# A change to a kernel

A Trainium2 kernel in raw Bass for eight cores. Each change is traced through the code before it is run; then its result is given, and at the end why.

## The inputs

From the reference program:

~~~python
kernel_name = 'mk_seq_preln_d1_jaxref_1024_73b811'
def setup_inputs(seed: int = 0):
    np.random.seed(seed)
    _w = jnp.asarray
    def _L0_attn_setup():
        import jax, jax.numpy as jnp
        import numpy as np
        B, S, D = (2, 2048, 1024)
        H, DH = (16, 64)
        WINDOW = 128
        key = jax.random.key(seed)
        k1, k2, k3 = jax.random.split(key, 3)
        x = jax.random.normal(k1, (B, S, D), dtype=jnp.float32)
        w_qkv = jax.random.normal(k2, (D, 3 * D), dtype=jnp.float32) * (1.0 / np.sqrt(D))
        w_out = jax.random.normal(k3, (D, D), dtype=jnp.float32) * (1.0 / np.sqrt(D))
        return {'x': x, 'w_qkv': w_qkv, 'w_out': w_out}
    _L0_attn_in = _L0_attn_setup()
    def _L0_ffn_setup():
        import jax, jax.numpy as jnp
        import numpy as np
        QB = 127.0
        EPS = 1e-05
        def _ste(x, q):
            return x + jax.lax.stop_gradient(q - x)
        def bitlinear(x, W, b):
            w_scale = jnp.clip(jnp.mean(jnp.abs(W)), EPS, None)
            Wq = _ste(W, jnp.clip(jnp.round(W / w_scale), -1.0, 1.0) * w_scale)
            x_scale = jnp.clip(jnp.max(jnp.abs(x), axis=-1, keepdims=True), EPS, None)
            xq = _ste(x, jnp.clip(jnp.round(x * (QB / x_scale)), -QB - 1.0, QB) * (x_scale / QB))
            return jnp.einsum('bnd,hd->bnh', xq, Wq) + b
        key = jax.random.key(seed)
        k0, k1, k2 = jax.random.split(key, 3)
        B, N, D = (8, 4096, 1024)
        H = int(D * 4.0)
        x = jax.random.normal(k0, (B, N, D), dtype=jnp.float32)
        W1 = jax.random.normal(k1, (H, D), dtype=jnp.float32) * 0.02
        b1 = jnp.zeros((H,), dtype=jnp.float32)
        W2 = jax.random.normal(k2, (D, H), dtype=jnp.float32) * 0.02
        b2 = jnp.zeros((D,), dtype=jnp.float32)
        return {'x': x, 'W1': W1, 'b1': b1, 'W2': W2, 'b2': b2}
    _L0_ffn_in = _L0_ffn_setup()
    _d = {
        "L0_attn_x": _L0_attn_in["x"],
        "L0_attn_w_qkv": _L0_attn_in["w_qkv"],
        "L0_attn_w_out": _L0_attn_in["w_out"],
        "L0_ffn_W1": _L0_ffn_in["W1"],
        "L0_ffn_b1": _L0_ffn_in["b1"],
        "L0_ffn_W2": _L0_ffn_in["W2"],
        "L0_ffn_b2": _L0_ffn_in["b2"],
    }
    _x0 = _d["L0_attn_x"]
    _d["L0_attn_x"] = jax.random.normal(jax.random.fold_in(jax.random.key(seed), 1), (16, 2048, 1024), dtype=_x0.dtype)
    del _x0
    return _d
~~~

## The kernel

This version passes the check below. Parts that the changes do not touch are left out, as marked.

~~~python
import numpy as np
import ml_dtypes
from contextlib import ExitStack
import concourse.bass as bass
import concourse.mybir as mybir
from concourse.bass_utils import run_bass_kernel_spmd
F32 = mybir.dt.float32
BF16 = mybir.dt.bfloat16
F16 = mybir.dt.float16
F8 = mybir.dt.float8e4
AF = mybir.ActivationFunctionType
ALU = mybir.AluOpType
AX = mybir.AxisListType
B, S, D = 16, 2048, 1024
NCORES = 8
SEQ_PC = B // NCORES
T = 128
TPS = S // T
DC = D // 128
HN, DH = 16, 64
HF = 4096
NEG = -1.0e9
RND = 1536.0
RNW = 192.0
BIG = 3.0e38
_SB_BASE = 16640
_SB_TOP = 229376
class Counts:
    def __init__(self):
        self.now = {}
        self.value = {}
        self.handle = {}
    def mark(self, kind, *key, n=1, ring=None):
        name = kind if ring is None else "%s_%d" % (kind, ring)
        self.now[name] = self.now.get(name, 0) + n
        self.value[(kind,) + key] = (name, self.now[name])
        return self.handle.get(name), n
    def at(self, kind, *key):
        name, v = self.value.get((kind,) + key, (None, 0))
        return self.handle.get(name), v
class Lane:
    def __init__(self, eng):
        self.e = eng
        self.met = {}
    def wait_ge(self, sem, value):
        if sem is not None and value > self.met.get(sem.name, 0):
            self.e.wait_ge(sem, value)
            self.met[sem.name] = value
    def hold(self, ins, sem, value):
        if sem is not None and value > self.met.get(sem.name, 0):
            ins._wait_ge(sem, value)
            self.met[sem.name] = value
        return ins
class Blank:
    def then_inc(self, sem, n):
        return self
    def op(self, *a, **k):
        return self
# ... lines 59 to 62 left out
def _plan(nt):
# ... lines 64 to 66 left out
    for i in range(28):
        tasks.append(("q1", i))
        tasks.append(("a2", i + 4))
    tasks += [("q1", i) for i in range(28, 32)]
    tasks += [("q2", i) for i in range(32)]
# ... lines 72 to 74 left out
    for j in range(7, nstep):
# ... lines 76 to 80 left out
        for _ in range(k):
            if n < ntask:
                at_step[j].append(n)
                n += 1
    assert n == ntask
    assert max(j for j in range(nstep) if at_step[j]) <= nstep - 10
    return tasks, at_step
def _build(nt):
    ntok = nt * T
# ... lines 90 to 93 left out
    x_d = nc.dram_tensor("xc", [ntok, D], F32, kind="ExternalInput").ap()
    wqkv_d = nc.dram_tensor("wqkv", [D, 3 * D], F32, kind="ExternalInput").ap()
    wout_d = nc.dram_tensor("wout", [D, D], F32, kind="ExternalInput").ap()
    w1_d = nc.dram_tensor("w1t", [D, HF], F32, kind="ExternalInput").ap()
    w2_d = nc.dram_tensor("w2t", [HF, D], F32, kind="ExternalInput").ap()
    b1_d = nc.dram_tensor("b1", [HF], F32, kind="ExternalInput").ap()
    b2_d = nc.dram_tensor("b2", [D], F32, kind="ExternalInput").ap()
    identb_d = nc.dram_tensor("identb", [128, 128], BF16, kind="ExternalInput").ap()
    masks_d = nc.dram_tensor("masks", [128, 384], F32, kind="ExternalInput").ap()
    y_d = nc.dram_tensor("y", [ntok, D], F32, kind="ExternalOutput").ap()
    x1_d = nc.dram_tensor("x1sp", [ntok, D], F32, kind="Internal").ap()
    cur = [_SB_BASE]
    def sb(name, n, dt, at=None):
        o = cur[0] if at is None else at
        o = (o + 31) & ~31
        h = nc._state.alloc_sbuf_tensor_at(name, [128, n], dt, offset=o)
        if at is None:
            cur[0] = o + n * mybir.dt.size(dt)
        return h.ap()
    identb = sb("identb", 128, BF16)
    masks = sb("masks", 384, F32)
# ... lines 115 to 141 left out
    kT = sb("kT", 3 * D, BF16)
    vh = [sb("vh%d" % i, D, BF16) for i in range(3)]
    msc_at = (cur[0] + 31) & ~31
    msc = [sb("msc%d" % i, D, F32) for i in range(2)]
    probs = [sb("probs%d" % i, D, BF16) for i in range(2)]
    PT_at = (cur[0] + 31) & ~31
    PT = [sb("PT%d" % i, D, BF16) for i in range(2)]
# ... lines 149 to 177 left out
    HT = [sb("HT%d" % i, 2 * D, BF16, at=qT_at + i * 4096) for i in range(4)]
    SX = [sb("SX%d" % i, 2 * D, BF16, at=msc_at + i * 4096) for i in range(3)]
# ... lines 180 to 183 left out
    def xo(t):
        return x1f[t % 2] if t >= nt - 2 else x1o[t % 2]
    tasks, at_step = _plan(nt)
    ntask = len(tasks)
    number = {k: n for n, k in enumerate(tasks)}
    step_of = {n: j for j in range(nstep) for n in at_step[j]}
    sum_step = {step_of[31] + 1: 0, step_of[91] + 1: 1}
    def slot(n):
        return n % 6 if n < 96 else n % 2
    before_in_slot = {}
    newest = {}
    for n in range(ntask):
        before_in_slot[n] = newest.get(slot(n))
        newest[slot(n)] = n
    rounded = [n for n in range(ntask) if tasks[n][0][0] == "q"]
    before_in_tern = {n: rounded[i - 2] for i, n in enumerate(rounded) if i >= 2}
    def task_src(n):
        kind, i = tasks[n]
        if kind in ("a1", "q1"):
            return w1_d[(i // 4) * 128:(i // 4 + 1) * 128,
                        (i % 4) * D:(i % 4 + 1) * D]
        return w2_d[i * 128:(i + 1) * 128, :]
    def is_q(n):
        return tasks[n][0][0] == "q"
    def pt_on_act(j):
        t, c = j // 4, j % 4
        return (c == 2 and any(is_q(n) for n in at_step[j])) or (t == lt and c < 2)
    bank_users = [("xlnT", 0), ("xlnT", 1), ("PT", 0)]
    for j in range(1, nstep):
        if j == 2:
            bank_users.append(("xlnT", 2))
        bank_users.append(("PT", j))
        if j - 1 in sum_step:
            bank_users.append(("ws0", sum_step[j - 1]))
    bank_users.append(("attnT", lt))
    tbank = {k: i % 2 for i, k in enumerate(bank_users)}
    tfreed = {k: bank_users[i - 2] for i, k in enumerate(bank_users) if i >= 2}
    pieces = []
    for g in range(3):
        for c in range(DC):
            pieces.append((wqkv_d[c * 128:(c + 1) * 128, g * D:(g + 1) * D],
                           wqkv[:, c * 3 * D + g * D:c * 3 * D + (g + 1) * D]))
    for c in range(DC):
        pieces.append((wout_d[c * 128:(c + 1) * 128, :],
                       wout[:, c * D:(c + 1) * D]))
    npc = len(pieces)
    def caster(i):
        if i >= 24 or (i >= 16 and i % 2):
            return "castG"
        return "castA" if i % 2 else "castV"
    def ubank(t, u):
        return (2, 3, 2, 3, 2, 3, 0, 1)[u] if t == 0 else u % 4
    MS = ("M4", "M3", "M1", "M2", "M5", "M6", "M7")
    INTO = {"M4": ((1, 0, 1), (0, 0, 1)), "M3": ((0, 1, 1), (1, 1, 1)),
# ... lines 238 to 240 left out
    NOUT = {}
# ... lines 242 to 244 left out
    USES = [("M3", "S1", "S6", "S5"), ("M5",), ("M2",),
            ("M4", "S1", "S7", "S2")]
    cnt = Counts()
    mark, at = cnt.mark, cnt.at
    with ExitStack() as ctx:
        def ps(name, n, dt):
            return ctx.enter_context(nc.psum_tensor(name, [128, n], dt)).ap()
# ... lines 252 to 258 left out
        def pe_program(pe):
            ffree = [None, None]
            ufree = [None] * 4
            def wait_key(key):
                if key is not None:
                    pe.wait_ge(*at(*key))
            def hold_key(m, key):
                if key is not None:
                    pe.hold(m, *at(*key))
            def x_pe(t):
                b = tbank["xlnT", t]
                pe.wait_ge(*at("const", "id"))
                for c in range(DC):
                    m = pe.e.transpose(out=tb[b][:, c * 128:(c + 1) * 128],
                                       in_=xln[:, c * 128:(c + 1) * 128],
                                       identity=identb)
                    if c == 0:
                        pe.hold(m, *at("xln", t))
                m.then_inc(*mark("X", t))
# ... lines 278 to 294 left out
            def v_pe_first(t):
                wait_key(ffree[0])
                wait_key(ffree[1])
                for c in range(DC):
                    pe.wait_ge(*at(caster(16 + c), 16 + c))
                    for half in range(2):
# ... lines 301 to 304 left out
                        if c == DC - 1:
                            m.then_inc(*mark("V", t, half))
                ffree[0] = ("vh", t, 0)
                ffree[1] = ("vh", t, 1)
            def v_pe(t, half):
                for c in range(DC):
                    o = c * 3 * D + 2 * D + half * 512
                    m = pe.e.matmul(out=fb[half],
                                    lhsT=xlnT[t % 2][:, c * 128:(c + 1) * 128],
                                    rhs=wqkv[:, o:o + 512],
                                    start=c == 0, stop=c == DC - 1)
                    if c == 0:
                        hold_key(m, ffree[half])
                m.then_inc(*mark("V", t, half))
                ffree[half] = ("vh", t, half)
            def keys_of(t, pr, lo):
                if t % TPS == 0:
                    return kT4[lo:lo + 64, t % 3, pr, :]
                s = t % 3
                if s == 0:
                    return kT4[lo:lo + 64, 0:3:2, pr, :]
                return kT4[lo:lo + 64, s - 1:s + 1, pr, :]
            def s_pe(j):
                t, c = j // 4, j % 4
                n = 128 if t % TPS == 0 else 256
                if j == 0:
                    pe.wait_ge(*at("kT", t, 0))
# ... lines 332 to 341 left out
                m.then_inc(*mark("S", j))
            def t_pe(j):
                nb = 1 if (j // 4) % TPS == 0 else 2
                b = tbank["PT", j]
                for hh in range(4):
                    for k in range(nb):
                        i = hh * 2 + k
                        m = pe.e.transpose(out=tb[b][:, i * 128:(i + 1) * 128],
                                           in_=probs[j % 2][:, i * 128:(i + 1) * 128],
                                           identity=identb)
                        if i == 0:
                            pe.hold(m, *at("EXP", j))
                m.then_inc(*mark("T", j))
            def av_pe(j):
                t, c = j // 4, j % 4
                if t % TPS == 0:
                    blocks = [t]
                elif t % 3 == 0:
                    blocks = [t, t - 1]
                else:
                    blocks = [t - 1, t]
                for hh in range(4):
                    h = 4 * c + hh
                    for k, bt in enumerate(blocks):
                        i = hh * 2 + k
                        m = pe.e.matmul(out=av[:, h * 64:(h + 1) * 64],
                                        lhsT=PT[j % 2][:, i * 128:(i + 1) * 128],
                                        rhs=vh[bt % 3][:, h * 64:(h + 1) * 64],
                                        start=k == 0, stop=k == len(blocks) - 1)
                        if hh == 0 and k == 0:
                            pe.hold(m, *at("PT", j))
                m.then_inc(*mark("AV", j))
            def o_pe(t, half, dst, free):
                pe.wait_ge(*at("attnT", t))
                if t == 0:
                    pe.wait_ge(*at("castG", 31))
                for c in range(DC):
                    o = c * D + half * 512
                    m = pe.e.matmul(out=dst, lhsT=attnT[:, c * 128:(c + 1) * 128],
                                    rhs=wout[:, o:o + 512],
                                    start=c == 0, stop=c == DC - 1)
                    if c == 0:
                        hold_key(m, free)
                m.then_inc(*mark("O", t, half))
            def at_pe(t):
                b = tbank["attnT", t]
                for c in range(DC):
                    m = pe.e.transpose(out=tb[b][:, c * 128:(c + 1) * 128],
                                       in_=attn[:, c * 128:(c + 1) * 128],
                                       identity=identb)
                    if c == 0:
                        pe.hold(m, *at("N", t, 1))
                m.then_inc(*mark("AT", t))
            def scale_pe(g):
                b = tbank["ws0", g]
                pe.wait_ge(*at("wsum", g))
                pe.e.matmul(out=tbf[b][:, 0:1], lhsT=ones,
                            rhs=wsc[:, 10 + g:11 + g], start=True,
                            stop=True).then_inc(*mark("WS", g))
            def w1_pe(t, u):
                b = ubank(t, u)
                pe.wait_ge(*at("xqT", t))
                for c in range(DC):
                    o = c * HF + u * 512
                    m = pe.e.matmul(out=ub[b], lhsT=xqT[t % 2][:, c * 128:(c + 1) * 128],
                                    rhs=W1q[:, o:o + 512],
                                    start=c == 0, stop=c == DC - 1)
                    if c == 0:
                        hold_key(m, ufree[b])
                m.then_inc(*mark("W1", t, u))
                ufree[b] = ("hb", t, u)
            def fill(t, c, h):
                if t == 0:
                    if c == 0:
                        v_pe(1, h)
                elif c == 2:
                    o_pe(t - 1, h, fb[h], ffree[h])
                    ffree[h] = ("R", t - 1, h)
                elif t < lt:
                    if c < 2:
                        qk_pe(t + 1, c, h)
                    else:
                        v_pe(t + 1, h)
                else:
                    u = {0: 0, 1: 2, 3: 4}[c] + h
                    ufree[2 + h] = ffree[h]
                    w1_pe(0, u)
                    ffree[h] = ufree[2 + h]
# ... lines 430 to 433 left out
                qk_pe(t, g, 1)
                if (t, g) == (0, 1):
                    s_pe(0)
            s_pe(1)
            t_pe(0)
            v_pe_first(0)
            for j in range(nstep):
                t, c = j // 4, j % 4
                if j and j + 1 < nstep:
                    s_pe(j + 1)
                if j == 2:
                    x_pe(2)
                fill(t, c, 0)
                if j >= 1:
                    av_pe(j - 1)
                    t_pe(j)
                fill(t, c, 1)
                if j - 1 in sum_step:
                    scale_pe(sum_step[j - 1])
            av_pe(nstep - 1)
            ufree[0] = ufree[1] = ("ttr", nstep - 1, 3)
            w1_pe(0, 6)
            w1_pe(0, 7)
            at_pe(lt)
            for h in range(2):
                o_pe(lt, h, av[:, h * 512:(h + 1) * 512], ("N", lt, 1))
            bfree = [("R", lt, 0), ("R", lt, 1), None, None]
            for k in bank_users:
                bfree[2 + tbank[k]] = k
            def hq_in(p, *quarters):
                for q in quarters:
                    for i in range(2):
                        pe.wait_ge(*at("hqT", 2 * p + q // 2, 2 * (q % 2) + i))
# ... lines 467 to 515 left out
        def dve_program(dv):
            def cast(i):
                dv.hold(dv.e.tensor_copy(out=pieces[i][1], in_=wst[i % 16]),
                        *at("wst", i)).then_inc(*mark("castV", i))
            def ln1_stats(t):
                c, x = lnc[t % 2], xr[t % 5]
                dv.hold(dv.e.bn_stats(out=c[:, 0:6], in_=x[:, 0:512]), *at("x", t))
                dv.e.bn_stats(out=c[:, 6:12], in_=x[:, 512:1024]).then_inc(
                    *mark("bn", t))
                dv.hold(dv.e.bn_aggr(out=c[:, 12:14], in_=c[:, 0:12]),
                        *at("bn", t)).then_inc(*mark("mv", t))
            def ttr(j):
                t, c = j // 4, j % 4
                n = 128 if t % TPS == 0 else 256
                if t % TPS == 0:
                    m = masks[:, 128:256]
                elif t % 3 == 0:
                    m = masks[:, 128:384]
                else:
                    m = masks[:, 0:256]
                dv.wait_ge(*at("const", "mask"))
                for pp in range(2):
                    for o in range(2):
                        hh = pp * 2 + o
                        col = 4 * c + hh
                        dv.hold(dv.e.tensor_tensor_reduce(
                            out=msc[j % 2][:, hh * 256:hh * 256 + n],
                            in0=sc[o][:, pp * 256:pp * 256 + n], in1=m,
                            scale=-0.125, scalar=BIG, op0=ALU.add, op1=ALU.min,
                            accum_out=cells[t % 2][:, col:col + 1]),
                            *at("S", j)).then_inc(*mark("ttr", j, hh))
            def pt_ev(j):
                b = tbank["PT", j]
                if (j // 4) % TPS == 0:
                    m = dv.e.tensor_copy(
                        out=PT[j % 2].rearrange("p (h n) -> p h n", h=4)[:, :, 0:128],
                        in_=tb[b].rearrange("p (h n) -> p h n", h=4)[:, :, 0:128])
                else:
                    m = dv.e.tensor_copy(out=PT[j % 2], in_=tb[b])
                dv.hold(m, *at("T", j)).then_inc(*mark("PT", j, ring=0))
            def norm(t, half):
                cl = cells[t % 2]
                r = cl[:, 32 + 8 * half:40 + 8 * half]
                dv.e.reciprocal(out=r, in_=cl[:, 16 + 8 * half:24 + 8 * half]
                                ).then_inc(*mark("rcp", t, half))
                dv.wait_ge(*at("rcp", t, half))
                dv.hold(dv.e.tensor_tensor(
                    out=attn[:, half * 512:(half + 1) * 512].rearrange(
                        "p (h d) -> p h d", h=8),
                    in0=av[:, half * 512:(half + 1) * 512].rearrange(
                        "p (h d) -> p h d", h=8),
                    in1=r.unsqueeze(2).to_broadcast([128, 8, 64]),
                    op=ALU.mult), *at("AV", 4 * t + 2 * half + 1)).then_inc(
                        *mark("N", t, half))
            def resid(t, half, src):
                x = xr[t % 5][:, half * 512:(half + 1) * 512]
                dv.hold(dv.e.scalar_tensor_tensor(
                    out=x, in0=src, scalar=1.0, in1=x, op0=ALU.mult, op1=ALU.add,
                    accum_out=rsum[:, 2 * t + half:2 * t + half + 1]),
                    *at("O", t, half)).then_inc(*mark("R", t, half))
            def ln2_sum(t):
                dv.hold(dv.e.tensor_tensor(out=rsum[:, 2 * t:2 * t + 1],
                                           in0=rsum[:, 2 * t:2 * t + 1],
                                           in1=rsum[:, 2 * t + 1:2 * t + 2],
                                           op=ALU.add),
                        *at("R", t, 1)).then_inc(*mark("rs", t))
                dv.hold(dv.e.tensor_scalar(out=nmean[:, t:t + 1],
                                           in0=rsum[:, 2 * t:2 * t + 1],
                                           scalar1=-1.0 / D, scalar2=None,
                                           op0=ALU.mult),
                        *at("rs", t)).then_inc(*mark("nmean", t))
            def abs_sum(n):
                kind, i = tasks[n]
                g = 0 if kind == "a1" else 1
                dv.hold(dv.e.tensor_reduce(out=absc[:, 32 * g + i:32 * g + i + 1],
                                           in_=stg[slot(n)], axis=AX.X, op=ALU.add,
                                           apply_absolute_value=True),
                        *at("stg", n)).then_inc(*mark("task", n, ring=0))
            def clamp(n):
                kind, i = tasks[n]
                if kind == "q1":
                    o = (i // 4) * HF + (i % 4) * D
                    dst = W1q[:, o:o + D]
                else:
                    dst = W2q[:, i * D:(i + 1) * D]
                w = tern[i % 2]
                dv.hold(dv.e.tensor_scalar(out=w, in0=w, scalar1=RNW + 1.0,
                                           scalar2=RNW - 1.0, op0=ALU.min,
                                           op1=ALU.max),
                        *at("task", n)).then_inc(*mark("ternc", n))
                dv.hold(dv.e.tensor_scalar(out=dst, in0=w, scalar1=-RNW, scalar2=None,
                                           op0=ALU.add, saturate=False),
                        *at("ternc", n)).then_inc(*mark("ternq", n))
            def scale_sum(g):
                dv.e.tensor_reduce(out=wsc[:, 10 + g:11 + g],
                                   in_=absc[:, 32 * g:32 * g + 32], axis=AX.X,
                                   op=ALU.add).then_inc(*mark("wsum", g))
            def scale(g):
                b, o = tbank["ws0", g], 5 * g
                dv.wait_ge(*at("WS", g))
                dv.e.tensor_scalar(out=wsc[:, o:o + 1], in0=tbf[b][:, 0:1],
                                   scalar1=1.0 / (HF * D), scalar2=1e-5,
                                   op0=ALU.mult, op1=ALU.max).then_inc(
                                       *mark("ws0", g))
                dv.wait_ge(*at("ws0", g))
                dv.e.reciprocal(out=wsc[:, o + 1:o + 2], in_=wsc[:, o:o + 1]
                                ).then_inc(*mark("rws", g))
                dv.e.tensor_scalar(out=wsc[:, o + 3:o + 4], in0=wsc[:, o:o + 1],
                                   scalar1=1.0 / 127.0, scalar2=None,
                                   op0=ALU.mult).then_inc(*mark("ws3", g))
# ... lines 626 to 630 left out
            def front_max(t):
# ... lines 632 to 637 left out
                dv.hold(dv.e.tensor_scalar(out=c[:, 1:2], in0=c[:, 0:1], scalar1=r2,
                                           scalar2=1e-5, op0=ALU.mult, op1=ALU.max),
                        *at("fm0", t)).then_inc(*mark("fm1", t))
                dv.hold(dv.e.reciprocal(out=c[:, 2:3], in_=c[:, 1:2]),
                        *at("fm1", t)).then_inc(*mark("fm2", t))
                dv.hold(dv.e.tensor_scalar(out=c[:, 3:4], in0=c[:, 2:3], scalar1=r2,
# ... lines 644 to 649 left out
            def front_q(t):
                if t:
                    dv.wait_ge(*at("xqT", t - 1))
                dv.hold(dv.e.tensor_scalar(out=xq, in0=x1f[t % 2],
                                           scalar1=fqc[t % 4][:, 3:4], scalar2=RND,
                                           op0=ALU.mult, op1=ALU.add),
                        *at("sq1", t)).then_inc(*mark("xqr", t))
                dv.hold(dv.e.tensor_scalar(out=xqb, in0=xq, scalar1=-RND,
                                           scalar2=None, op0=ALU.add),
                        *at("xqr", t)).then_inc(*mark("xq", t))
            def pre_gelu(t, u):
                dv.wait_ge(*at("b1", u // 2))
                if t == 0 and u >= 4:
                    dv.wait_ge(*at("gelu", t, u - 4))
                dv.hold(dv.e.scalar_tensor_tensor(
                    out=hb[u % 4], in0=ub[ubank(t, u)], scalar=fqc[t % 4][:, 4:5],
                    in1=b1s[u // 2][:, (u % 2) * 512:(u % 2 + 1) * 512],
                    op0=ALU.mult, op1=ALU.add), *at("W1", t, u)).then_inc(
                        *mark("hb", t, u))
            def hmax(t, r):
                dv.hold(dv.e.tensor_reduce(out=fhc[t % 4][:, r:r + 1],
                                           in_=hbuf[:, r * 1024:(r + 1) * 1024],
                                           axis=AX.X, op=ALU.max,
                                           apply_absolute_value=True),
                        *at("gelu", t, 2 * r + 1)).then_inc(*mark("hmax", t, r))
            def fh(t):
                c = fhc[t % 4]
                dv.hold(dv.e.tensor_reduce(out=c[:, 5:6], in_=c[:, 0:5], axis=AX.X,
                                           op=ALU.max),
                        *at("hmax", t, 3)).then_inc(*mark("fh0", t))
                dv.hold(dv.e.reciprocal(out=c[:, 6:7], in_=c[:, 5:6]),
                        *at("fh0", t)).then_inc(*mark("fh1", t))
                dv.hold(dv.e.tensor_scalar(out=c[:, 7:8], in0=c[:, 6:7],
# ... lines 683 to 725 left out
            def pair(p):
                pre = p < np_ - 1
                b, a = 2 * p + 3, 2 * p + 2
                return pre, a, b
            ln1_stats(0)
            cast(0)
# ... lines 732 to 746 left out
            for j in range(nstep):
# ... lines 748 to 754 left out
                elif late and c in (1, 2):
                    pre_gelu(0, 2 * c - 1)
                for n in at_step[j]:
                    if tasks[n][0][0] == "a" and tasks[n][1] % 2 == 0:
                        abs_sum(n)
                if c == 1:
                    for n in at_step[j]:
                        if is_q(n):
                            clamp(n)
                if c == 0 and t >= 1:
                    norm(t - 1, 1)
                if c == 2:
                    if t >= 1:
                        resid(t - 1, 0, fb[0])
                    norm(t, 0)
                if j and not pt_on_act(j):
                    pt_ev(j)
                if late and c < 2:
                    pre_gelu(0, 2 * c)
                if c != 1:
                    for n in at_step[j]:
                        if is_q(n):
                            clamp(n)
                if c == (1 if t else 0) and t + 2 < nt:
                    ln1_stats(t + 2)
                if j in sum_step:
                    scale_sum(sum_step[j])
                if j - 1 in sum_step:
                    scale(sum_step[j - 1])
                if t == nt - 2 and c == 1:
                    front_max(0)
# ... lines 786 to 816 left out
            for p in range(np_):
                a, b = 2 * p + 2, 2 * p + 3
                last, more = p == np_ - 1, p + 2 < np_
                if not last:
                    for t in (a, b):
                        for u in range(8):
                            pre_gelu(t, u)
                            if t == (a if p else b):
                                n = {1: "S1", 2: "S6", 3: "S2", 4: "S7",
                                     5 if p == 0 else 6: "S5"}.get(u)
                                if n is not None:
                                    asum(p, n)
                            if u % 2 == 1 and u >= 3:
# ... lines 830 to 852 left out
        def act_program(ac):
            def cast(i):
                ac.hold(ac.e.activation(out=pieces[i][1], in_=wst[i % 16],
                                        func=AF.Copy),
                        *at("wst", i)).then_inc(*mark("castA", i))
            def ln1_rstd(t):
                c = lnc[t % 2]
                ac.wait_ge(*at("konst"))
                ac.hold(ac.e.activation(out=c[:, 14:15], in_=c[:, 13:14], func=AF.Ln,
                                        bias=c_eps),
                        *at("mv", t)).then_inc(*mark("ln_a", t))
                ac.e.activation(out=c[:, 17:18], in_=c[:, 12:13], func=AF.Copy,
                                scale=-1.0).then_inc(*mark("ln_n", t))
                ac.hold(ac.e.activation(out=c[:, 15:16], in_=c[:, 14:15], func=AF.Exp,
                                        scale=-0.5),
                        *at("ln_a", t)).then_inc(*mark("ln_r", t))
                ac.hold(ac.e.activation(out=c[:, 16:17], in_=c[:, 17:18],
                                        func=AF.Identity, scale=c[:, 15:16]),
                        *at("ln_r", t)).then_inc(*mark("ln", t))
            def x_ev(t):
                ac.hold(ac.e.activation(out=xlnT[t % 2], in_=tb[tbank["xlnT", t]],
                                        func=AF.Copy),
                        *at("X", t)).then_inc(*mark("xlnT", t))
            def qk_ev(t, g, half):
                if g == 0:
                    dst = qT[t % 2][:, half * 512:(half + 1) * 512]
                else:
                    o = (t % 3) * D + half * 512
                    dst = kT[:, o:o + 512]
                ac.hold(ac.e.activation(out=dst, in_=fb[half], func=AF.Copy),
                        *at("QK", g, t, half)).then_inc(
                            *mark("kT" if g else "qT", t, half))
            def v_ev(t, half):
                ac.hold(ac.e.activation(out=vh[t % 3][:, half * 512:(half + 1) * 512],
                                        in_=fb[half], func=AF.Copy),
                        *at("V", t, half)).then_inc(*mark("vh", t, half))
            def ex(j, hh):
                t, c = j // 4, j % 4
                n = 128 if t % TPS == 0 else 256
                col = 4 * c + hh
                cl = cells[t % 2]
                m = ac.e.activation(out=probs[j % 2][:, hh * 256:hh * 256 + n],
                                    in_=msc[j % 2][:, hh * 256:hh * 256 + n],
                                    func=AF.Exp, bias=cl[:, col:col + 1],
                                    scale=-1.0, accum_out=cl[:, 16 + col:17 + col])
                ac.hold(m, *at("ttr", j, hh))
                if hh == 3:
                    m.then_inc(*mark("EXP", j))
            def pt_ev(j):
                b = tbank["PT", j]
                if (j // 4) % TPS == 0:
                    m = ac.e.activation(
                        out=PT[j % 2].rearrange("p (h n) -> p h n", h=4)[:, :, 0:128],
                        in_=tb[b].rearrange("p (h n) -> p h n", h=4)[:, :, 0:128],
                        func=AF.Copy)
                else:
                    m = ac.e.activation(out=PT[j % 2], in_=tb[b], func=AF.Copy)
                ac.hold(m, *at("T", j)).then_inc(*mark("PT", j, ring=1))
            def ln2_sq(t):
                if t == lt:
                    ac.wait_ge(*at("sq", t - 1))
                ac.hold(ac.e.activation(out=junk, in_=xr[t % 5], func=AF.Square,
                                        bias=nmean[:, t:t + 1],
                                        accum_out=ssq[:, t:t + 1]),
                        *at("nmean", t)).then_inc(*mark("sq", t))
            def ln2_rstd(g):
                t0, t1 = (0, nt - 4) if g == 0 else (nt - 4, nt)
                ac.e.activation(out=rstd2[:, t0:t1], in_=ssq[:, t0:t1], func=AF.Ln,
                                scale=1.0 / D, bias=c_eps).then_inc(
                                    *mark("rstd2a", g))
                ac.hold(ac.e.activation(out=rstd2[:, t0:t1], in_=rstd2[:, t0:t1],
                                        func=AF.Exp, scale=-0.5),
                        *at("rstd2a", g)).then_inc(*mark("rstd2", g))
            def abs_sum(n):
                kind, i = tasks[n]
                g = 0 if kind == "a1" else 1
                s = stg[slot(n)]
                ac.hold(ac.e.activation(out=s, in_=s, func=AF.Abs,
                                        accum_out=absc[:, 32 * g + i:32 * g + i + 1]),
                        *at("stg", n)).then_inc(*mark("task", n, ring=1))
            def at_ev(t):
                ac.hold(ac.e.activation(out=attnT, in_=tb[tbank["attnT", t]],
                                        func=AF.Copy),
                        *at("AT", t)).then_inc(*mark("attnT", t))
            def gelu(t, u):
                ac.hold(ac.e.activation(out=hbuf[:, u * 512:(u + 1) * 512],
                                        in_=hb[u % 4], func=AF.Gelu),
                        *at("hb", t, u)).then_inc(*mark("gelu", t, u))
            def rnd(t, r):
                if t >= 2:
                    ac.wait_ge(*at("hqT", t - 2, r))
                if t == 0:
                    ac.wait_ge(*at("O", lt, 1))
                ac.hold(ac.e.activation(out=hq[t % 2][:, r * 1024:(r + 1) * 1024],
                                        in_=hbuf[:, r * 1024:(r + 1) * 1024],
                                        func=AF.Identity, bias=c_rnd,
                                        scale=fhc[t % 4][:, 7:8]),
                        *at("fh", t)).then_inc(*mark("rnd", t, r))
                ac.hold(ac.e.activation(out=hqb[t % 2][:, r * 1024:(r + 1) * 1024],
                                        in_=hq[t % 2][:, r * 1024:(r + 1) * 1024],
                                        func=AF.Identity, bias=c_off),
# ... lines 954 to 978 left out
            for j in range(nstep):
                t, c = j // 4, j % 4
                late = t == lt
                if j == 1:
                    v_ev(1, 1)
                elif t >= 1 and c in (1, 2) and not late:
                    qk_ev(t + 1, c - 1, 1)
                elif t >= 2 and c == 0:
# ... lines 987 to 996 left out
                if j == 2:
                    x_ev(2)
                if j == 0:
                    v_ev(1, 0)
                elif t >= 1 and not late:
                    if c < 2:
                        qk_ev(t + 1, c, 0)
                    elif c == 3:
                        v_ev(t + 1, 0)
                for n in at_step[j]:
                    if tasks[n][0][0] == "a" and tasks[n][1] % 2 == 1:
                        abs_sum(n)
                if j and j + 1 < nstep:
                    ex(j + 1, 2)
                    ex(j + 1, 3)
                if j and pt_on_act(j):
                    pt_ev(j)
                if t == nt - 2 and c == 0:
                    ln2_rstd(0)
                if late and c == 2:
                    for u in range(4):
                        gelu(0, u)
            at_ev(lt)
            for u in range(4, 8):
                gelu(0, u)
            for t in range(1, nt):
                pend = t % 2 == 1 or t == 2
                if pend:
                    rnd(t - 1, 0)
                    rnd(t - 1, 1)
                for u in range(8):
                    if not pend or u >= 4:
                        gelu(t, u)
                    elif u < 2:
# ... lines 1031 to 1043 left out
        def pool_program(po):
            def cast(i):
                po.hold(po.e.tensor_scalar(out=pieces[i][1], in0=wst[i % 16],
                                           scalar1=1.0, scalar2=0.0, op0=ALU.mult,
                                           op1=ALU.add),
                        *at("wst", i)).then_inc(*mark("castG", i))
            def xln_(t):
                c = lnc[t % 2]
                if t == 1 or t == 2:
                    po.wait_ge(*at("xlnT", t - 1))
                po.hold(po.e.tensor_scalar(out=xln, in0=xr[t % 5],
                                           scalar1=c[:, 15:16], scalar2=c[:, 16:17],
                                           op0=ALU.mult, op1=ALU.add),
                        *at("ln", t)).then_inc(*mark("xln", t))
            def round_up(n):
                kind, i = tasks[n]
                g = 0 if kind == "q1" else 1
                po.wait_ge(*at("rws", g))
                if n in before_in_tern:
                    po.wait_ge(*at("ternq", before_in_tern[n]))
                po.hold(po.e.tensor_scalar(out=tern[i % 2], in0=stg[slot(n)],
                                           scalar1=wsc[:, 5 * g + 1:5 * g + 2],
                                           scalar2=RNW, op0=ALU.mult, op1=ALU.add),
                        *at("stg", n)).then_inc(*mark("task", n, ring=2))
            def spill(t):
                po.wait_ge(*at("R", t, 1))
                po.e.dma_start(out=x1_d[t * T:(t + 1) * T, :], in_=xr[t % 5]
                               ).then_inc(*mark("spill", t, n=16, ring=t % 5))
            def front(t):
                x = x1f[t % 2]
                po.hold(po.e.tensor_scalar(out=x, in0=x, scalar1=1.0,
                                           scalar2=nmean[:, t:t + 1], op0=ALU.mult,
                                           op1=ALU.add),
                        *at("x1", t)).then_inc(*mark("xc", t))
            def add_bias(t):
                x = xo(t)
                po.wait_ge(*at("b2"))
                if t < nt - 2:
                    po.wait_ge(*at("S5", t // 2))
                po.hold(po.e.tensor_tensor(out=x, in0=x, in1=b2b, op=ALU.add),
                        *at("xo", t)).then_inc(*mark("xbias", t))
            def blk(i, j, c):
                return W3[:, 16 * i + 4 * c:16 * i + 4 * c + 4,
                          512 * j:512 * j + 512]
            def wsum(name, c):
                def new(x):
                    return x[:, c * 2048:(c + 1) * 2048].rearrange(
                        "p (k n) -> p k n", k=4)
                o, a, b, f = {
# ... lines 1093 to 1102 left out
                elif name == "X6":
                    po.wait_ge(*at("X3", c))
                    po.wait_ge(*at("O", lt, 1))
                    po.wait_ge(*at("AV", nstep - 1))
                    po.wait_ge(*at("AT", lt))
                    po.wait_ge(*at("xq", 3))
# ... lines 1109 to 1171 left out
        def sp_program(sp):
            def load_x(t):
                if t >= 5:
                    sp.wait_ge(*at("spill", t - 5))
                    sp.wait_ge(*at("sq", t - 5))
                sp.e.dma_start(out=xr[t % 5], in_=x_d[t * T:(t + 1) * T, :]
                               ).then_inc(*mark("x", t, n=16, ring=t % 5))
            def piece_load(i):
                if i >= 16:
                    sp.wait_ge(*at(caster(i - 16), i - 16))
                sp.e.dma_start(out=wst[i % 16], in_=pieces[i][0]).then_inc(
                    *mark("wst", i, n=16, ring=i % 16))
            def transposed(x):
                return x.rearrange("p (c k) -> p c k", c=8)
            def x_tr(t):
                sp.wait_ge(*at("xln", t))
                sp.e.dma_start_transpose(out=transposed(xlnT[t % 2]), in_=xln
                                         ).then_inc(
                                             *mark("xlnT", t, n=16, ring=t % 2))
            def at_tr(t):
                sp.wait_ge(*at("N", t, 1))
                sp.e.dma_start_transpose(out=transposed(attnT), in_=attn).then_inc(
                    *mark("attnT", t, n=16, ring=0))
            def task_load(n):
                if before_in_slot[n] is not None:
                    sp.wait_ge(*at("task", before_in_slot[n]))
                else:
                    sp.wait_ge(*at("castG", 31))
                sp.e.dma_start(out=stg[slot(n)], in_=task_src(n)).then_inc(
                    *mark("stg", n, n=16, ring=slot(n)))
            todo = list(range(ntask))
            def issued(n):
                return step_of[n] if not is_q(n) else step_of[n] - 1
            def loads(j, early):
                while todo:
                    b = before_in_slot[todo[0]]
                    if b is not None and not (issued(b) < j or
                                              issued(b) == j and not early):
                        break
                    task_load(todo.pop(0))
            def load_x1(t):
                if t < 2:
                    sp.wait_ge(*at("spill", nt - 5 + t))
                    sp.wait_ge(*at("sq", nt - 5 + t))
                else:
                    sp.wait_ge(*at("xq", t - 2))
                sp.wait_ge(*at("spill", t))
                sp.e.dma_start(out=x1f[t % 2], in_=x1_d[t * T:(t + 1) * T, :]
                               ).then_inc(*mark("x1", t, n=16, ring=t % 2))
            def load_xo(t):
                if t < 2:
                    sp.wait_ge(*at("spill", nt - 2 + t))
                    sp.wait_ge(*at("sq", nt - 2 + t))
                elif t >= nt - 2:
                    sp.wait_ge(*at("xq", t))
                else:
                    sp.wait_ge(*at("y", t - 2, 0))
                    sp.wait_ge(*at("y", t - 2, 1))
                sp.wait_ge(*at("spill", t))
                sp.e.dma_start(out=xo(t), in_=x1_d[t * T:(t + 1) * T, :]).then_inc(
                    *mark("xo", t, n=16, ring=t % 2 + (0 if t >= nt - 2 else 2)))
            def load_bias(i):
                if i == 4:
                    sp.wait_ge(*at("V", lt, 1))
                    sp.e.dma_start(out=b2b, in_=b2_d.partition_broadcast(128)
                                   ).then_inc(*mark("b2", n=16))
                    return
                if i:
                    sp.wait_ge(*at("V", lt, 1))
                else:
                    sp.wait_ge(*at("ternq", ntask - 1))
                sp.e.dma_start(out=b1s[i],
                               in_=b1_d[i * D:(i + 1) * D].partition_broadcast(128)
                               ).then_inc(*mark("b1", i, n=16, ring=i))
            def xt(t):
                sp.wait_ge(*at("xq", t))
                if t >= 2:
                    sp.wait_ge(*at("W1", t - 2, 7))
                else:
                    sp.wait_ge(*at("V", nt - 2 + t, 1))
                sp.e.dma_start_transpose(out=transposed(xqT[t % 2]), in_=xqb
                                         ).then_inc(
                                             *mark("xqT", t, n=16, ring=t % 2))
            def tq(t, r):
                q, p = (t % 2) * 2 + r // 2, t // 2
# ... lines 1257 to 1260 left out
                else:
                    sp.wait_ge(*at("S", nstep - 1))
                    sp.wait_ge(*at("AV", nstep - 1))
                sp.e.dma_start_transpose(
                    out=transposed(HT[q][:, (r % 2) * 1024:(r % 2 + 1) * 1024]),
                    in_=hqb[t % 2][:, r * 1024:(r + 1) * 1024]).then_inc(
                        *mark("hqT", t, r, n=16, ring=(t % 2) * 4 + r))
            def store(t, n):
                sp.wait_ge(*at("out", t, n, NOUT[t % 2, n]))
                sp.e.dma_start(out=y_d[t * T:(t + 1) * T, n * 512:(n + 1) * 512],
                               in_=xo(t)[:, n * 512:(n + 1) * 512]).then_inc(
                                   *mark("y", t, n, n=16, ring=(t % 2) * 2 + n))
            load_x(0)
            sp.e.dma_start(out=identb, in_=identb_d).then_inc(
                *mark("const", "id", n=16))
            for i in range(8):
                piece_load(i)
                if i == 3:
                    load_x(1)
            sp.wait_ge(*at("const", "id"))
            sp.e.dma_start(out=masks, in_=masks_d).then_inc(
                *mark("const", "mask", n=16))
            for i in range(8, 24):
                piece_load(i)
            load_x(2)
            for i in range(24, 32):
                piece_load(i)
            load_x(3)
            load_x(4)
            for j in range(nstep):
                t, c = j // 4, j % 4
                if j == 5 or (c in (1, 3) and todo and todo[0] >= 96):
                    loads(j, True)
                if c == 2 and 1 <= t and t + 2 < nt:
                    x_tr(t + 2)
                if c == 0 and t >= 1:
                    at_tr(t - 1)
                    if 2 <= t and t + 3 < nt:
                        load_x(t + 3)
                    if j > 5:
                        loads(j, False)
                if c == 2 and j > 5:
                    loads(j, False)
                if t == nt - 3 and c == 3:
                    load_x1(0)
                    load_bias(0)
                if t == nt - 2 and c == 1:
# ... lines 1308 to 1321 left out
            for p in range(np_):
                a, b = 2 * p + 2, 2 * p + 3
                last, more = p == np_ - 1, p + 2 < np_
                if more:
# ... lines 1326 to 1329 left out
                    load_x1(b + 2)
                elif not last:
                    load_xo(2 * p)
                    load_xo(2 * p + 1)
# ... lines 1334 to 1339 left out
                if more:
                    xt(a + 2)
                if not last:
                    tq(b, 2)
                    tq(b, 3)
# ... lines 1345 to 1350 left out
                store(2 * p + 1, 0)
                if not last:
                    tq(a, 2)
                    tq(a, 3)
# ... lines 1355 to 1363 left out
        cnt.handle = {name: ctx.enter_context(nc.semaphore(name))
# ... lines 1365 to 1372 left out
    mybir.codegen_inst_isa_subclasses(nc)
    return nc
def _consts():
    identb = np.eye(128, dtype=ml_dtypes.bfloat16)
    a = np.arange(128)[:, None]
    b = np.arange(128)[None, :]
    m_prev = np.where(b > a, 0.0, NEG).astype(np.float32)
    m_cur = np.where(b <= a, 0.0, NEG).astype(np.float32)
    masks = np.concatenate([m_prev, m_cur, m_prev], axis=1)
    return identb, np.ascontiguousarray(masks)
_NC_CACHE = {}
def kernel(L0_attn_x, L0_attn_w_qkv, L0_attn_w_out, L0_ffn_W1, L0_ffn_b1,
# ... lines 1385 to 1392 left out
    identb, masks = _consts()
    nt = SEQ_PC * TPS
    if nt not in _NC_CACHE:
        _NC_CACHE[nt] = _build(nt)
    nc = _NC_CACHE[nt]
    in_maps = []
    for c in range(NCORES):
        xs = np.ascontiguousarray(
            x[c * SEQ_PC:(c + 1) * SEQ_PC].reshape(SEQ_PC * S, D))
        in_maps.append({
            "xc": xs, "wqkv": wqkv, "wout": wout, "w1t": w1t, "w2t": w2t,
            "b1": b1, "b2": b2, "identb": identb,
            "masks": masks,
        })
    res = run_bass_kernel_spmd(nc, in_maps, core_ids=list(range(NCORES)))
    return np.concatenate(
        [r["y"].reshape(SEQ_PC, S, D) for r in res.results], axis=0)
~~~

## The check

Each version is built for the chip and then run in the instruction-level simulator with its race detector on. The run must end, and the outputs must be finite and agree with the reference within bounds. A version can fail by a data race, a semaphore race, a deadlock, NaN or inf, wrong values, a read of memory that it has not written, or a refusal by the build. The simulator fills memory that was never written with NaN and refuses most reads of bytes that still belong to an earlier tile.

## Change 1, to the kernel above

~~~diff
--- before.py
+++ after.py
@@ -205,6 +205,8 @@
         return w2_d[i * 128:(i + 1) * 128, :]
     def is_q(n):
         return tasks[n][0][0] == "q"
+    def pt_dma(j):
+        return (j // 4) % TPS != 0 and j % 4 in (1, 3)
     def pt_on_act(j):
         t, c = j // 4, j % 4
         return (c == 2 and any(is_q(n) for n in at_step[j])) or (t == lt and c < 2)
@@ -212,7 +214,8 @@
     for j in range(1, nstep):
         if j == 2:
             bank_users.append(("xlnT", 2))
-        bank_users.append(("PT", j))
+        if not pt_dma(j):
+            bank_users.append(("PT", j))
         if j - 1 in sum_step:
             bank_users.append(("ws0", sum_step[j - 1]))
     bank_users.append(("attnT", lt))
@@ -360,6 +363,9 @@
                     blocks = [t, t - 1]
                 else:
                     blocks = [t - 1, t]
+                if pt_dma(j):
+                    pe.wait_ge(*at("vh", t, 1))
+                    pe.wait_ge(*at("N", t - 1, c // 2))
                 for hh in range(4):
                     h = 4 * c + hh
                     for k, bt in enumerate(blocks):
@@ -446,7 +452,8 @@
                 fill(t, c, 0)
                 if j >= 1:
                     av_pe(j - 1)
-                    t_pe(j)
+                    if not pt_dma(j):
+                        t_pe(j)
                 fill(t, c, 1)
                 if j - 1 in sum_step:
                     scale_pe(sum_step[j - 1])
@@ -534,6 +541,8 @@
                 else:
                     m = masks[:, 0:256]
                 dv.wait_ge(*at("const", "mask"))
+                if j >= 2 and pt_dma(j - 2):
+                    dv.wait_ge(*at("EXP", j - 2))
                 for pp in range(2):
                     for o in range(2):
                         hh = pp * 2 + o
@@ -556,8 +565,10 @@
             def norm(t, half):
                 cl = cells[t % 2]
                 r = cl[:, 32 + 8 * half:40 + 8 * half]
-                dv.e.reciprocal(out=r, in_=cl[:, 16 + 8 * half:24 + 8 * half]
-                                ).then_inc(*mark("rcp", t, half))
+                dv.hold(dv.e.reciprocal(out=r,
+                                        in_=cl[:, 16 + 8 * half:24 + 8 * half]),
+                        *at("EXP", 4 * t + 2 * half + 1)).then_inc(
+                            *mark("rcp", t, half))
                 dv.wait_ge(*at("rcp", t, half))
                 dv.hold(dv.e.tensor_tensor(
                     out=attn[:, half * 512:(half + 1) * 512].rearrange(
@@ -607,6 +618,8 @@
                                            op0=ALU.add, saturate=False),
                         *at("ternc", n)).then_inc(*mark("ternq", n))
             def scale_sum(g):
+                dv.wait_ge(*at("task", number["a1" if g == 0 else "a2", 31]))
+                dv.wait_ge(*at("task", number["a1" if g == 0 else "a2", 30]))
                 dv.e.tensor_reduce(out=wsc[:, 10 + g:11 + g],
                                    in_=absc[:, 32 * g:32 * g + 32], axis=AX.X,
                                    op=ALU.add).then_inc(*mark("wsum", g))
@@ -767,7 +780,7 @@
                     if t >= 1:
                         resid(t - 1, 0, fb[0])
                     norm(t, 0)
-                if j and not pt_on_act(j):
+                if j and not pt_on_act(j) and not pt_dma(j):
                     pt_ev(j)
                 if late and c < 2:
                     pre_gelu(0, 2 * c)
@@ -891,6 +904,8 @@
                 n = 128 if t % TPS == 0 else 256
                 col = 4 * c + hh
                 cl = cells[t % 2]
+                if j >= 2 and pt_dma(j - 2):
+                    ac.wait_ge(*at("PT", j - 2))
                 m = ac.e.activation(out=probs[j % 2][:, hh * 256:hh * 256 + n],
                                     in_=msc[j % 2][:, hh * 256:hh * 256 + n],
                                     func=AF.Exp, bias=cl[:, col:col + 1],
@@ -1009,7 +1024,7 @@
                 if j and j + 1 < nstep:
                     ex(j + 1, 2)
                     ex(j + 1, 3)
-                if j and pt_on_act(j):
+                if j and pt_on_act(j) and not pt_dma(j):
                     pt_ev(j)
                 if t == nt - 2 and c == 0:
                     ln2_rstd(0)
@@ -1188,6 +1203,13 @@
                 sp.e.dma_start_transpose(out=transposed(xlnT[t % 2]), in_=xln
                                          ).then_inc(
                                              *mark("xlnT", t, n=16, ring=t % 2))
+            def p_tr(j):
+                sp.wait_ge(*at("EXP", j))
+                sp.wait_ge(*at("AV", j - 2))
+                sp.e.dma_start_transpose(out=transposed(PT[j % 2]), in_=probs[j % 2]
+                                         ).then_inc(
+                                             *mark("PT", j, n=16,
+                                                   ring=2 + j // 2 % 2))
             def at_tr(t):
                 sp.wait_ge(*at("N", t, 1))
                 sp.e.dma_start_transpose(out=transposed(attnT), in_=attn).then_inc(
@@ -1289,6 +1311,8 @@
             load_x(4)
             for j in range(nstep):
                 t, c = j // 4, j % 4
+                if pt_dma(j):
+                    p_tr(j)
                 if j == 5 or (c in (1, 3) and todo and todo[0] >= 96):
                     loads(j, True)
                 if c == 2 and 1 <= t and t + 2 < nt:
~~~

### Trace

1. Hunks in diff order.
 - `pt_dma(j)`: true for odd columns (c of 1 or 3) when `t % TPS != 0`.
 - `bank_users`: `("PT", j)` dropped for those j, so `tbank` alternates over a shorter list.
 - `av_pe`: waits on `vh` and `N` added for those j.
 - main PE loop: `t_pe(j)` skipped for those j.
 - `ttr`: wait on `EXP(j-2)` before `msc[j%2]` is written.
 - `norm`: the reciprocal holds on `EXP(4t+2*half+1)`.
 - `scale_sum`: waits on the `task` counts of items 31 and 30.
 - DVE and ACT `pt_ev`: skipped for those j.
 - `ex`: wait on `PT(j-2)` before `probs[j%2]` is written.
 - `p_tr` on SP: DMA transpose of `probs` into `PT`, semaphores `PT_2` and `PT_3`; called at the top of step j.

2. Shape and legality of `p_tr`. Source `probs[1]` is [128, 1024] bf16. The destination is `transposed(PT[1])`, [128, 8, 128], so block i of PT is the transpose of columns i*128 on. That is the layout `t_pe` gave (`tb[b][:, i*128:...]` from the same columns), and `av_pe` reads `PT[:, i*128:...]`. The Trainium skill's DMA page asks for a 2-byte dtype, an SBUF destination and issue from SP or ACT; all hold. Since `t % 16 != 0`, n = 256 and four heads fill all 1024 columns, so no unwritten column is moved. The page also warns about transposes in flight from two streams: `x_tr`, `at_tr`, `xt`, `tq` and `p_tr` all issue from SP, hence one stream.

3. Does the source hold complete data? `sp.wait_ge(*at("EXP", j))`; EXP is incremented on head 3, the last of four activations on ACT's FIFO. Yes.

4. WAR on `PT[1]`. j = 5 waits AV(3), j = 7 AV(5), j = 127 AV(125). At tile 16, PT(65) is written by DVE after T(65), and PE issued `av_pe(63)`, which waited for PT(63), before `t_pe(65)`. Then `p_tr(69)` waits AV(67). Closed by `sp.wait_ge(*at("AV", j - 2))`.

5. WAR on `probs[1]`. Formerly ex(7) was safe because S(7) follows T(5) in PE. T(5) is gone; `if j >= 2 and pt_dma(j - 2): ac.wait_ge(*at("PT", j - 2))` covers it, also for j = 65 after PT(63). Even j keep the old chain: S(j) at PE step j-1 follows T(j-2) at step j-2.

6. WAR on `msc[1]`. ttr(7) overwrites what EXP(5) read. The T link is lost, and `dv.wait_ge(*at("EXP", j - 2))` replaces it.

7. Semaphore rings. `ring=2 + j // 2 % 2`: j = 5 gives 2, 7 gives 3, 9 gives 2 again, 11 gives 3. Could PT(9) start adding before the waits for PT(5) have passed? `p_tr(9)` waits AV(7), behind `av_pe(5)`'s wait on PE, and EXP(9), behind ex(7)'s wait on ACT. Both waiters are past, and each wait is for a full multiple of 16, as the DMA page requires. Only one DMA per semaphore is in flight.

8. PSUM `av`. Half 0 is one 2 KiB bank, half 1 the next. av(4t+1) waits N(t-1,0) and av(4t+3) waits N(t-1,1), matching `c // 2`. What of even columns whose PT lies on ACT? av(4t+2) there needs N(t-1,1): PE has already waited PT(4t), made by DVE after `norm(t - 1, 1)` in step 4t. For t = lt, PT(4lt) is on ACT; av(4lt) needs N(lt-1,0), from DVE step 4lt-2. T(4lt) holds EXP(4lt), which holds ttr(4lt). The call of ttr is left out, but with `s_pe(j + 1)` issued at PE step j and ACT's ex(j+1) at step j, it falls at DVE step 4lt-1, after the norm. av(4lt+2) has PT on DVE, since `at_step` ends by nstep-10, and so comes after N(lt-1,1). Ordered.

9. `vh` is waited for explicitly by odd columns. For even ones, `qk_pe(t+1, 0, h)` at column 0 comes behind `ffree[h] = ("vh", t, h)`; lines of `qk_pe` are left out, though EXP(4t+1) and its successors on ACT also follow the evacuation.

10. The `tb` banks. In steady state the users are PT(4t), PT(4t+2), PT(4t+4), in alternating banks. t_pe(4t+4) reuses the bank of PT(4t), and PE passed `av_pe(4t)`, which waited for that PT, three steps before. With `ws0` inserted at an even step j: PT(j), ws0, PT(j+2). PT(j+2) shares with PT(j-2), or with PT(j) when ws0 sits between; av(j) precedes it at step j+1. The user that reuses ws0's bank, t_pe(j+4), holds an EXP whose ttr follows `scale` on DVE. At the end attnT reuses PT(124)'s bank and `bfree` gets ("PT", 126), a marked key. No lookup of a dropped key is printed: `t_pe` and both `pt_ev` are guarded, including j = 125, where `pt_on_act` is also true.

11. Orders that DVE took from the lost T waits. The reciprocal in `norm(t,0)` reads row sums for columns 0 and 1, and EXP(4t+1) covers both; half 1 has EXP(4t+3). `scale_sum` reads `absc`: item 31 is odd, on ACT; item 30 is even, on DVE; each engine's earlier items complete before. The keys exist in `number`. `front_max(0)` at step 121 needs `rstd2`: ACT issues `ln2_rstd(0)` after ex(121,3), so the old T(121) never covered it; its own wait is in left-out lines. `ln2_rstd(0)` on ACT reads `ssq`: ex(121) follows ttr(121), which now waits EXP(119), the same reach as before.

12. Deadlock through SP. `p_tr(j)` needs EXP(j) (ACT step j-1) and AV(j-2) (PE step j-1). Its first consumers are `av_pe(j)` at PE step j+1 and ex(j+2) at ACT step j+1. Ahead of it SP has items of steps up to j-1: `at_tr(t-1)` needs N(t-1,1) at DVE step 4t; `load_x(t+3)` needs spill(t-2) and sq(t-2), from about step 4t; `x_tr(t+2)` needs xln(t+2), from statistics at 4t+1. None needs PE or ACT at step j+1 by the printed lines. Task loads behind `p_tr`: with slots n % 2, a task of step s loads at SP step s or earlier, and an odd `p_tr` there needs only DVE step j-1, so clamps are not starved. `load_bias(0)` at step 119 waits for the last ternq, at step 118 or earlier. The calls in lines 1308 to 1321 are left out, so the placement of `xt(0)` cannot be checked against `p_tr(125)`.

13. Aliases. `SX[2]` lies over `probs`, and `SX[0..1]` over `msc`. The last DMA read of `probs` is PT(127), which AV(127) waits for; DVE holds AV(127) in `norm(lt, 1)`, Pool's X6 waits `AV`, and SP's first `tq` does too. Pool's other waits are left out.

14. Weighing. Every edge lost with the PE transpose is replaced where the printed lines show a need: probs, msc, av, row sums, absc. The riskiest new access is the DMA's read of `probs[1]` against ex(j+2), closed by `ac.wait_ge(*at("PT", j - 2))`. The remaining risk is a cycle through SP or a transitive wait in left-out lines. The forecast is a pass.

Verdict before the run: it passes the check (chance of passing: 80 in 100).

### Result

The version passed the check. It also gave the right result on a Trainium2 chip.

## Why change 1 passed

A near version failed with a data race:

~~~text
RaceCondition: Single-core race (core 0)
WRITE(msc1_99) without proper synchronization with prior op READ(msc1_99) which is Activation instruction #72, but this WRITE is only synchronized with Activation instructions through #67.
Prior Instruction I-13946 : ACT Activation wait:S[ttr]>=29 out=[dt.bfloat16@probs1_101_set:[[1024, 128], [1, 256]], dt.float32@cells1_52_set+28:[[48, 128], [1, 1]]] in=[dt.float32@msc1_99_set:[[1024, 128], [1, 256]], dt.float32@cells1_52_set+12:[[48, 128], [1, 1]], -1, 0] func=ActivationFunctionType.Exp 
[cut]
~~~

From that version to this one:

~~~diff
--- before.py
+++ after.py
@@ -542,4 +542,6 @@
                     m = masks[:, 0:256]
                 dv.wait_ge(*at("const", "mask"))
+                if j >= 2 and pt_dma(j - 2):
+                    dv.wait_ge(*at("EXP", j - 2))
                 for pp in range(2):
                     for o in range(2):
@@ -564,6 +566,8 @@
                 cl = cells[t % 2]
                 r = cl[:, 32 + 8 * half:40 + 8 * half]
-                dv.e.reciprocal(out=r, in_=cl[:, 16 + 8 * half:24 + 8 * half]
-                                ).then_inc(*mark("rcp", t, half))
+                dv.hold(dv.e.reciprocal(out=r,
+                                        in_=cl[:, 16 + 8 * half:24 + 8 * half]),
+                        *at("EXP", 4 * t + 2 * half + 1)).then_inc(
+                            *mark("rcp", t, half))
                 dv.wait_ge(*at("rcp", t, half))
                 dv.hold(dv.e.tensor_tensor(
@@ -615,4 +619,6 @@
                         *at("ternc", n)).then_inc(*mark("ternq", n))
             def scale_sum(g):
+                dv.wait_ge(*at("task", number["a1" if g == 0 else "a2", 31]))
+                dv.wait_ge(*at("task", number["a1" if g == 0 else "a2", 30]))
                 dv.e.tensor_reduce(out=wsc[:, 10 + g:11 + g],
                                    in_=absc[:, 32 * g:32 * g + 32], axis=AX.X,
~~~

The change takes the PE transpose out of the odd columns of every tile but the first of a sequence, and with it the wait `*at("T", j)` that DVE met in `pt_ev(j)`. That wait had also told DVE that EXP(j) was complete, because `t_pe` holds on `EXP`. The place most easily broken is therefore `msc[j % 2]`: `ttr(j)` rewrites what ACT's `ex(j - 2)` read, and for an odd column such as j = 9 nothing else printed brings EXP(j-2) to DVE in time. The line that keeps it right is `dv.wait_ge(*at("EXP", j - 2))` under `if j >= 2 and pt_dma(j - 2):`.

The near version lacks that line, and its run shows the result: WRITE(msc1_99) is not ordered after READ(msc1_99) by an `Exp` activation that writes probs1_101_set and takes its bias from cells1_52_set+12. The same activation writes its row sum to cells1_52_set+28; `ex` puts the row sum 16 columns after the bias, so the offsets count elements, and +12 is column 12, head 0 of c = 3. `S[ttr]>=29` agrees: with four counts for each j, the 29th is j = 7, head 0. The writer's instruction is cut off; `ttr` is the only printed writer of `msc`, and the next call to rewrite `msc[1]` after `ex(7)` is `ttr(9)`. The rule comes from the message: a write needs synchronization with the earlier read on another engine. The same lost wait also served `norm` and `scale_sum`; their new waits differ in the diff, but no run shows them failing alone.

The trace in hindsight. The forecast was right. Step 6 decided it: it named the lost T link for `msc` and the wait that replaces it, which is the near version's fault. Step 11 covered the other two restored waits.

Step 10 is false in "In steady state the users are PT(4t), PT(4t+2), PT(4t+4), in alternating banks" for the first tile of a sequence: with `t % TPS == 0` all columns stay in `bank_users`, so tile 16 lists PT(64), PT(65), PT(66), PT(67).

The pass settles, for the simulator, the doubts of steps 8, 9, 11, 12 and 13, which rested partly on left-out lines: the call of `ttr`, `qk_pe`, `front_max`, the SP calls and Pool's waits. The chip run also gave the right result.

To carry over. When a change moves a step off an engine, list every other buffer whose reuse relied on the removed wait, here `msc`, the row sums in `cells` and `absc`, and check that each still has a wait or an explicit drain from which the completion of the original producer or reader follows.
